# A change to a kernel

A Trainium2 kernel in raw Bass. Each change is traced through the code before it is run; then its result is given, and at the end why.

## The inputs

From the reference program:

~~~python
kernel_name = 'mk_early_fusion_d1_tok_img256_08f12c'
~~~

The reference program's inputs, by name, type and shape:

~~~text
x: float32 [8, 1, 224, 224]
txt: float32 [8, 77, 256]
L0_tok_W: float32 [256, 49]
L0_tok_b: float32 [256]
L0_tok_pos: float32 [1, 1024, 256]
L0_attn_Wq: float32 [256, 256]
L0_attn_bq: float32 [256]
L0_attn_Wk: float32 [256, 256]
L0_attn_bk: float32 [256]
L0_attn_Wv: float32 [256, 256]
L0_attn_bv: float32 [256]
L0_attn_Wo: float32 [256, 256]
L0_attn_bo: float32 [256]
L0_ffn_Wr: float32 [256, 8]
L0_ffn_br: float32 [8]
L0_ffn_W1: float32 [8, 256, 512]
L0_ffn_b1: float32 [8, 512]
L0_ffn_W2: float32 [8, 512, 256]
L0_ffn_b2: float32 [8, 256]
L0_ffn_gamma: float32 [256]
L0_ffn_beta: float32 [256]
~~~

## The kernel

This version passes the check below. Parts that the changes do not touch are left out, as marked.

~~~python
from contextlib import ExitStack
import concourse.bass as bass
from concourse import mybir
F32 = mybir.dt.float32
F32R = mybir.dt.float32r
U32 = mybir.dt.uint32
I32 = mybir.dt.int32
ALU = mybir.AluOpType
ACT = mybir.ActivationFunctionType
AX_X = mybir.AxisListType.X
AX_XY = mybir.AxisListType.XY
P = 128
NB = 8
IMG, PATCH = 224, 7
SIDE = IMG // PATCH
NIMG = SIDE * SIDE
PD = PATCH * PATCH
KD = 2 * PD
NTXT = 77
S = NIMG + NTXT
D = 256
DH = D // P
# ... lines 23 to 25 left out
NT = (S + P - 1) // P
TC = 3
NC = NT // TC
CW = TC * P
LASTR = S - (NT - 1) * P
LASTW = S - (NC - 1) * CW
SW = S // 3
SE = S + S % 2
VW = D + 2
# ... lines 35 to 38 left out
NIT = NIMG // P
NF = TOPK * FQ
# ... lines 41 to 43 left out
KR = RB + PD + 1
# ... lines 45 to 50 stand in the diff
        def sb(name, shape, dt=F32, into=ctx):
            return into.enter_context(nc.sbuf_tensor(name, shape, dt))
        def sem(name):
            return ctx.enter_context(nc.semaphore(name))
        zr = ExitStack()
        Z_r = sb("Z_r", [P, NB * NT, D], F32R, zr)
        zr.close()
        Z = sb("Z", [P, NB * NT, D])
# ... lines 59 to 70 left out
        vt = nc.dram_tensor("vt", (2, NTX, D), F32, kind="Internal").ap()
# ... lines 72 to 79 left out
        wl = ExitStack()
        wq_sb = sb("wq_sb", [P, DH, D], F32, wl)
        wk_sb = sb("wk_sb", [P, DH, D], F32, wl)
        wv_sb = sb("wv_sb", [P, DH, D], F32, wl)
        wo_sb = sb("wo_sb", [P, DH, D], F32, wl)
        woT = sb("woT", [P, DH, D], F32, wl)
# ... lines 86 to 92 left out
        txf = sb("txf", [P, NXT, D], F32, wl)
        A_f = sb("A_f", [P, DH, D], F32, wl)
# ... lines 95 to 102 stand in the diff
        EK_f = sb("EK_f", [P, DH, KR], F32, wl)
        EK_hi = sb("EK_hi", [P, DH, KR], F32R, wl)
        EK_lo = sb("EK_lo", [P, DH, KR], F32R, wl)
        mk5 = sb("mk5", [P, NXT], F32, wl)
        cst = sb("cst", [P, 1], F32, wl)
        qb = sb("qb", [P, 1], F32, wl)
        qm = sb("qm", [P, 1], F32, wl)
        tst = sb("tst", [P, NXT, 6], F32, wl)
        tmv = sb("tmv", [P, NXT, 2], F32, wl)
# ... lines 112 to 117 stand in the diff
        Q = sb("Q", [KR, 2, 4, CW], F32R, ph)
        buf = sb("buf", [P, 3, S], F32, ph)
# ... lines 120 to 122 left out
        XT_hi = sb("XT_hi", [P, DH, NTX], F32R, pl)
        XT_lo = sb("XT_lo", [P, DH, NTX], F32R, pl)
# ... lines 125 to 135 left out
        posb = sb("posb", [P, NIT, D], F32, ph)
        VP = sb("VP", [P, NIT, VW], F32, ph)
        stat = sb("stat", [KR, NIMG], F32, ph)
        vf = sb("vf", [P, TC, VW], F32, ph)
        Kf = sb("Kf", [KR, CW], F32, ph)
        pst = sb("pst", [KD, CW], F32R, ph)
        v_bias = sb("v_bias", [P, VW], F32, ph)
        wt_hi = sb("wt_hi", [KD, D], F32R, ph)
        wt_lo = sb("wt_lo", [KD, D], F32R, ph)
# ... lines 145 to 160 left out
        smax = sb("smax", [P, TC, 4], F32, ph)
        qk = sb("qk", [P, TC, 2], F32, ph)
        mask = sb("mask", [P, 2 * NIT], F32, ph)
# ... lines 164 to 195 left out
        ps = ctx.enter_context(nc.psum_tensor("ps", [P, 8, 512], F32))
        scores = ps[:, 0:3, 0:SW]
        T0, T1, T2, AUX, OB = 3, 4, 5, 6, 7
# ... lines 199 to 202 left out
        ld_wv = sem("ld_wv")
# ... lines 204 to 209 left out
        st_out = [sem(f"st_out{s}") for s in range(3)]
        tv_lo = sem("tv_lo")
        tv_out = [sem(f"tv_out{k}") for k in range(2)]
        t_ready = sem("t_ready")
# ... lines 214 to 224 stand in the diff
        ld_ffn = sem("ld_ffn")
# ... lines 226 to 237 left out
        su_pool = sem("su_pool")
        ld_bias = sem("ld_bias")
        tx_mv = sem("tx_mv")
        su_act = sem("su_act")
        vp_turned = sem("vp_turned")
        im1_hi = sem("im1_hi")
        su_pe = sem("su_pe")
# ... lines 245 to 253 left out
        r_done = sem("r_done")
        k_stat = sem("k_stat")
        ppr_done = sem("ppr_done")
# ... lines 257 to 280 left out
        k_mul = sem("k_mul")
# ... lines 282 to 293 left out
        quarter_act = sem("quarter_act")
# ... lines 295 to 298 left out
        vp_done = sem("vp_done")
        kt_ready = sem("kt_ready")
        kt_hi = sem("kt_hi")
        tv_f = sem("tv_f")
        tv_hi = sem("tv_hi")
# ... lines 304 to 312 stand in the diff
        r_a = sem("r_a")
        w1h_hid = sem("w1h_hid")
        f_ready = sem("f_ready")
        h_lod = sem("h_lod")
# ... lines 317 to 327 stand in the diff
        q_lo = sem("q_lo")
        v_lo = sem("v_lo")
        m_qk = sem("m_qk")
        v_sum = sem("v_sum")
# ... lines 332 to 334 left out
        rs_done = sem("rs_done")
# ... lines 336 to 354 left out
        def nrows(c, j):
            return LASTR if c == NC - 1 and j == TC - 1 else P
# ... lines 357 to 364 left out
        def z_at(t, r):
            return Z[0:r, bass.ds(t, 1), :].rearrange("p o d -> p (o d)")
# ... lines 367 to 372 left out
        def images(c):
            return min(TC, NIT - c * TC)
        def img_index(b, c, j):
            return b * NIT + c * TC + j
        def patches(b, lo=0, n=NIMG):
# ... lines 378 to 411 left out
        def steps(**named):
            at, n = {}, 0
            for name, count in named.items():
# ... lines 415 to 421 stand in the diff
        def tx_rows(k):
            return min(P, NTX - k * P)
# ... lines 424 to 432 left out
            return i // (NT - 1) * NT + i % (NT - 1) + 1
# ... lines 434 to 440 stand in the diff
        def _(sp):
# ... lines 442 to 444 left out
            def load_pos(k):
                n = NIT // 2
# ... lines 447 to 455 stand in the diff
            tokens = txt.rearrange("b p d -> (b p) d")
            full = NTX // P
            sp.dma_start(txf[:, 0:full, :], tokens[0:full * P, :].rearrange("(k p) d -> p k d", p=P)).then_inc(ld_txf, 16)
# ... lines 459 to 468 left out
            def write_piece(n):
# ... lines 470 to 481 left out
                sp.dma_start(pp[row:row + r, lo:lo + w], stage_at(n, w, r)).then_inc(st_out[n % 3], 16)
            def write_text(k):
# ... lines 484 to 490 stand in the diff
                row = NIMG + b * NTXT if i == NT - 1 else i * P
# ... lines 492 to 494 left out
                at = NIMG + b * NTXT
                sp.dma_start(buf[0:r, t % 3, NIMG:S], pp[row:row + r, at:at + NTXT]).then_inc(ld_pp[t % 3], 16)
            def load_text(b):
                rows = slice(b * NTXT, (b + 1) * NTXT)
                if not b:
# ... lines 500 to 553 stand in the diff
            sp.wait_ge(r_v, TOP_AT)
# ... lines 555 to 811 left out
        def _(act):
# ... lines 813 to 821 left out
            def stage(b, c):
                n = images(c) * P
                act.wait_ge(v_ready, img_index(b, c, 0))
                act.activation(pst[:, 0:n], patches(b, c * CW, n), ACT.Copy).then_inc(staged, 1)
            def copy_rstd(b, c, bank):
                w = images(c) * P
                act.wait_ge(r_ready, b * NC + c + 1)
                act.activation(r_at(b)[:, c * CW:c * CW + w], ps[:, bank, 0:w], ACT.Copy).then_inc(r_done, 1)
            def high_k(b, c):
                w = images(c) * P
                act.wait_ge(k_mul, b * NC + c + 1)
                act.wait_ge(k_stat, b * NC + c + 1)
                act.activation(k_at(0, b, c * CW, w), Kf[:, 0:w], ACT.Identity, bias=kb[0:KR]).then_inc(k_hi, 1)
            def high_q(b, c, bank):
                m = b * NC + c
                w = images(c) * P
                act.wait_ge(q_add, m + 1)
                act.activation(Q[:, 0, m % 4, 0:w], ps[0:KR, bank, 0:w], ACT.Copy).then_inc(q_hi, 1)
# ... lines 840 to 863 left out
            def high_g(i, g, w, banks):
                for hd in range(DH):
                    act.wait_ge(g_ready, DH * i + hd + 1)
                    act.activation(G_hi[:, g, hd, 0:w], ps[:, banks[hd], 0:w], ACT.Copy).then_inc(g_hi, 1)
            def piece(n, r, w):
                act.wait_ge(pp_ready, pieces_before(n) + 1)
                if n >= 3:
                    act.wait_ge(st_out[n % 3], 16 * (n // 3))
                act.activation(stage_at(n, w, r), ps[0:r, 2 * (n % 2), 0:w], ACT.Copy).then_inc(pp_a, 1)
# ... lines 873 to 885 left out
            def copy_VP(T, bank):
                act.wait_ge(vp_ready, T + 1)
                act.activation(VP[:, T, :], ps[:, bank, 0:VW], ACT.Copy).then_inc(vp_done, 1)
            def high_kt(i, bank, **how):
                act.wait_ge(kt_ready, i + 1)
                act.activation(kt_at(i, 0), ps[0:KR, bank, 0:NTX // 2], ACT.Identity, **how).then_inc(kt_hi, 1)
# ... lines 892 to 900 stand in the diff
                act.activation(wk_sb[:, h, :], wk_sb[:, h, :], ACT.Identity, bias=mqk[:, 1, h:h + 1]).then_inc(wqk_centred, 1)
            act.wait_ge(su_pe, PE_STEP["wot_turned"] + 1)
            act.activation(woT[:].rearrange("p h d -> p (h d)"), ps[:, 6, :], ACT.Copy).then_inc(su_act, 1)
# ... lines 904 to 944 left out
            for k in range(NXT):
                r = tx_rows(k)
                act.wait_ge(su_pool, POOL_STEP["tx_nm"] + k + 1)
                act.activation(txf[0:r, k, :], txf[0:r, k, :], ACT.Identity, bias=tnm[0:r, k:k + 1], scale=trs[0:r, k:k + 1]
# ... lines 949 to 954 stand in the diff
            act.wait_ge(stat_ready, 1)
            act.activation(stat[:, 0:512], ps[0:KR, 6, :], ACT.Copy).then_inc(stat_done, 1)
            act.wait_ge(stat_ready, 2)
# ... lines 958 to 1022 stand in the diff
                for j in range(TC):
                    for u in range(NC):
                        act.wait_ge(t_ready, NC * (t + j) + u + 1)
                        act.activation(PT_hi[:, TC * u:TC * (u + 1), :].rearrange("p a b -> p (a b)"),
                                       ps[:, TB[u], 0:CW], ACT.Copy).then_inc(t_hi, 1)
                    if j == 0:
                        if has_next:
# ... lines 1030 to 1041 stand in the diff
                    if j == 1 and has_next:
# ... lines 1043 to 1135 left out
        def _(dve):
            def piece(n, r, w):
                dve.wait_ge(pp_ready, pieces_before(n) + 2)
                if n >= 3:
                    dve.wait_ge(st_out[n % 3], 16 * (n // 3))
                dve.tensor_copy(stage_at(n, 2 * w, r)[:, w:2 * w], ps[0:r, 2 * (n % 2) + 1, 0:w]).then_inc(pp_d, 1)
# ... lines 1142 to 1150 left out
            def low_fold(i, g, w, banks):
                for hd in range(DH):
                    dve.wait_ge(g_hi, DH * i + hd + 1)
                    dve.tensor_tensor(G_lo[:, g, hd, 0:w], ps[:, banks[hd], 0:w], G_hi[:, g, hd, 0:w].bitcast(F32),
                                      ALU.subtract).then_inc(g_lo, 1)
# ... lines 1156 to 1169 left out
            def low_kt(i, bank, mul, add):
# ... lines 1171 to 1173 left out
                dve.tensor_scalar(tmp, ps[0:KR, bank, 0:NTX // 2], mul, add, ALU.mult, ALU.add).then_inc(kt_sum, 1)
                dve.wait_ge(kt_sum, i + 1)
# ... lines 1176 to 1203 stand in the diff
                for j in range(n):
                    dve.wait_ge(h_done, i + j + 1)
# ... lines 1206 to 1211 left out
            def static_q(b, c, bank):
                w = images(c) * P
                q = ps[0:RA + 2, bank, 0:w]
                dve.wait_ge(q_ready, b * NC + c + 1)
                dve.tensor_tensor(q, q, stat[0:RA + 2, c * CW:c * CW + w], ALU.add).then_inc(q_add, 1)
# ... lines 1217 to 1229 left out
            def low_q(b, c, bank):
# ... lines 1231 to 1235 left out
            def value_sum(b, c, j, bank):
                i = img_index(b, c, j)
                if b or c:
# ... lines 1239 to 1244 stand in the diff
                dve.wait_ge(rs1_done, b * NC + c + 1)
                dve.scalar_tensor_tensor(out=vf[:, j, :], in0=vf[:, j, :], scalar=rs1[:, c * TC + j:c * TC + j + 1],
                                         in1=v_bias[:], op0=ALU.mult, op1=ALU.add).then_inc(v_f, 1)
            def chunk_mask(b, c):
                m = b * NC + c
                n = images(c)
                at = (b % 2) * NIT + c * TC
# ... lines 1252 to 1258 left out
            def low_v(b, c, j):
                dve.wait_ge(v_hi, img_index(b, c, j) + 1)
                dve.tensor_tensor(v_at(1, b, c * TC + j, P), vf[:, j, 0:D], v_at(0, b, c * TC + j, P).bitcast(F32),
                                  ALU.subtract).then_inc(v_lo, 1)
# ... lines 1263 to 1273 left out
            def invert_sum(b, c, j):
# ... lines 1275 to 1277 left out
                dve.reciprocal(smax[0:r, j, 2:3], smax[0:r, j, 1:2]).then_inc(rinv_done, 1)
            def mask_sum(b, c, j):
                t = b * NT + c * TC + j
# ... lines 1281 to 1288 stand in the diff
                dve.wait_ge(rs_done, t + 1)
                dve.wait_ge(zb_ready, t + 1)
# ... lines 1291 to 1296 stand in the diff
# ... lines 1297 to 1375 left out
            dve.wait_ge(su_pe, PE_STEP["ws_ready"] + 1)
            dve.tensor_copy(wvs_hi[:], ps[0:KD, 5, 0:VW]).then_inc(su_dve, 1)
            dve.wait_ge(su_dve, DVE_STEP["ws_hi"] + 1)
# ... lines 1379 to 1444 stand in the diff
                for j in range(TC):
# ... lines 1446 to 1453 left out
# ... lines 1454 to 1471 stand in the diff
                        if more:
                            shift(*nxt(b, c), 0)
                        if has_next:
                            for k, bank in zip(range(1, images(c)), (T0, T1)):
                                value_sum(b + 1, c, k, bank)
                            chunk_mask(b + 1, c)
# ... lines 1478 to 1483 stand in the diff
                dve.wait_ge(w1_hid, TOPK * b + k + 1)
                dve.tensor_tensor(w1_lo[:, k].rearrange(v), w1_raw[:, k].rearrange(v),
                                  w1_hi[:, k].rearrange(v).bitcast(F32), ALU.subtract).then_inc(w1_lod, 1)
# ... lines 1487 to 1612 left out
        def _(pe):
            def turn(dst, src, rows):
                return pe.transpose(dst[:, 0:rows], src[0:rows], ident[0:rows, 0:rows])
            def three(dst, lhs, rhs):
# ... lines 1617 to 1621 left out
# ... lines 1622 to 1633 stand in the diff
                    T = c * TC + j
                    m = pe.matmul(ps[:, bank, j * P:(j + 1) * P], rs1[:, T:T + 1].to_broadcast([P, P]), ident[:],
                                  start=True, stop=True)
                m.then_inc(r_ready, 1)
            def keys(b, c, bank):
                w = images(c) * P
                pe.matmul(ps[0:RB, bank, 0:w], selk_hi[:], pst[:, 0:w], start=True, stop=False)
                pe.matmul(ps[0:RB, bank, 0:w], selk_lo[:], pst[:, 0:w], start=False, stop=True).then_inc(k_ready, 1)
            def queries(b, c, bank):
# ... lines 1643 to 1650 left out
            def values(b, c, j, bank):
                p = pst[:, j * P:(j + 1) * P]
                pe.matmul(ps[:, bank, 0:VW], p, wvs_hi[:], start=True, stop=False)
                pe.matmul(ps[:, bank, 0:VW], p, wvs_lo[:], start=False, stop=True).then_inc(v_ready, 1)
# ... lines 1655 to 1679 left out
            def attend(b, c, j, us=range(NC)):
                t = b * NT + c * TC + j
# ... lines 1682 to 1693 stand in the diff
# ... lines 1694 to 1718 left out
            def fold_g(g, X, lo, w, banks):
                for hd in range(DH):
                    three(ps[:, banks[hd], 0:w], [[A[:, h, hd * P:(hd + 1) * P] for h in range(DH)] for A in (A_hi, A_lo)],
                          [halves(Y, lo, w) for Y in X]).then_inc(g_ready, 1)
# ... lines 1723 to 1733 left out
            def pos_txt(T):
                pair(NIT + T, T // 4, (T % 4) * P, P, (XT_hi, XT_lo), NTX // 2)
            def txt_pos(k):
                pair(2 * NIT + 2 * k, k // 4, (k % 4) * P, tx_rows(k), (XP_hi, XP_lo), 512)
# ... lines 1738 to 1751 left out
            def pos_values(T, bank):
                value_of([halves(X, T * P, P) for X in (XP_hi, XP_lo)], P, bank).then_inc(vp_ready, 1)
# ... lines 1754 to 1756 left out
            def folded(bank, w, E, X, lo, done):
                three(ps[0:KR, bank, 0:w], [[W[:, h, :] for h in range(DH)] for W in E],
                      [halves(Y, lo, w) for Y in X]).then_inc(done, 1)
# ... lines 1760 to 1767 left out
            for ho in range(DH):
                for he in range(DH):
# ... lines 1770 to 1775 stand in the diff
                    m = pe.matmul(ps[:, 5, hd * D:(hd + 1) * D], wq_sb[:, he, hd * P:(hd + 1) * P], wk_sb[:, he, :],
# ... lines 1777 to 1781 left out
# ... lines 1782 to 1794 stand in the diff
                    m = pe.transpose(ps[:, 6, he * D + ho * P:he * D + (ho + 1) * P],
# ... lines 1796 to 1878 left out
            folded(6, 512, (E_hi, E_lo), (XP_hi, XP_lo), 0, stat_ready)
# ... lines 1880 to 1982 stand in the diff
                n = images(c)
# ... lines 1984 to 2135 left out
~~~

## The check

Each version is built for the chip and then run in the instruction-level simulator with its race detector on. The run must end, and the outputs must be finite and agree with the reference within bounds. A version can fail by a data race, a semaphore race, a deadlock, NaN or inf, wrong values, a read of memory that it has not written, or a refusal by the build. The simulator fills memory that was never written with NaN and refuses most reads of bytes that still belong to an earlier tile.

## Change 1, to the kernel above

~~~diff
--- before.py
+++ after.py
@@ -45,6 +45,7 @@
 NTX = NB * NTXT
 NXT = (NTX + P - 1) // P
 PIECES = 2 * NIT + 2 * NXT
+SPARE = 96
 NG1 = SIDE // 4
 def build(nc, x, txt, Wt, bt, pos, Wq, bq, Wk, bk, Wv, bv, Wo, bo, Wr, br, W1, b1, W2, b2, gamma, beta, out):
     with ExitStack() as ctx:
@@ -95,8 +96,6 @@
         At_f = sb("At_f", [P, DH, D], F32, wl)
         A_hi = sb("A_hi", [P, DH, D], F32R, wl)
         A_lo = sb("A_lo", [P, DH, D], F32R, wl)
-        WV_hi = sb("WV_hi", [P, DH, VW], F32R, wl)
-        WV_lo = sb("WV_lo", [P, DH, VW], F32R, wl)
         E_f = sb("E_f", [P, DH, KR], F32, wl)
         E_hi = sb("E_hi", [P, DH, KR], F32R, wl)
         E_lo = sb("E_lo", [P, DH, KR], F32R, wl)
@@ -112,6 +111,10 @@
         tve = sb("tve", [P, NXT], F32, wl)
         trs = sb("trs", [P, NXT], F32, wl)
         tnm = sb("tnm", [P, NXT], F32, wl)
+        tqk = sb("tqk", [P, 2], F32, wl)
+        spare = sb("spare", [P, SPARE], F32, wl)
+        WV_hi = sb("WV_hi", [P, DH, VW], F32R, wl)
+        WV_lo = sb("WV_lo", [P, DH, VW], F32R, wl)
         wl.close()
         V0 = sb("V0", [P, 2, NT, D], F32R, ph)
         K0 = sb("K0", [KR, 2, SE], F32R, ph)
@@ -214,11 +217,12 @@
         ld_pp = [sem(f"ld_pp{s}") for s in range(3)]
         im1_lo = sem("im1_lo")
         s_ready = sem("s_ready")
+        kq_in = sem("kq_in")
         o_ready = sem("o_ready")
-        kq_in = sem("kq_in")
         vt_in = sem("vt_in")
         kt_lo = sem("kt_lo")
         kq_out = sem("kq_out")
+        g_lo = sem("g_lo")
         tv_mask = sem("tv_mask")
         mk_out = sem("mk_out")
         x2s_ready = sem("x2s_ready")
@@ -304,9 +308,9 @@
         su_dve = sem("su_dve")
         wqk_centred = sem("wqk_centred")
         tx_norm = sem("tx_norm")
+        quarter_dve = sem("quarter_dve")
         stat_ready = sem("stat_ready")
         stat_done = sem("stat_done")
-        quarter_dve = sem("quarter_dve")
         t_hi = sem("t_hi")
         w1_hid = sem("w1_hid")
         xf_hid = sem("xf_hid")
@@ -317,11 +321,10 @@
         gelu_done = sem("gelu_done")
         h_hid = sem("h_hid")
         xp_lo = sem("xp_lo")
-        g_lo = sem("g_lo")
         lay_lo = sem("lay_lo")
         kt_sum = sem("kt_sum")
+        tv_ready = sem("tv_ready")
         tv_qk = sem("tv_qk")
-        tv_ready = sem("tv_ready")
         h_ready = sem("h_ready")
         h_done = sem("h_done")
         k_ready = sem("k_ready")
@@ -415,7 +418,7 @@
                 at[name] = n
                 n += count
             return at
-        PE_STEP = steps(wot_turned=1, a_ready=1, wv_folded=1, at_ready=1, wtt_ready=1, cols_ready=1, aw_ready=1, sel_ready=1, cm_ready=1, brow_ready=1, ws_ready=1)
+        PE_STEP = steps(wot_turned=1, wv_folded=1, a_ready=1, at_ready=1, wtt_ready=1, cols_ready=1, aw_ready=1, sel_ready=1, cm_ready=1, brow_ready=1, ws_ready=1)
         ACT_STEP = steps(wot_done=1, a_hi=1, a_copied=1, fold_done=1, at_copied=1, cols_done=1, e_hi=2, cm_copied=1, vb_done=2, wv_hi=1)
         DVE_STEP = steps(mq_sum=2, mq_done=1, a_lo=1, wt_first=1, wt_done=1, e_done=6, e_lo=2, sel_hi=2, sel_done=2, kb_done=2, wv_lo=1, ws_hi=1, ws_done=1)
         POOL_STEP = steps(c_zero=2, c_ident=1, c_fold=1, c_e=2, c_tx=1, c_clear=7, c_sel=3, c_bbc=4, tx_ve=1, tx_rs=2, tx_nm=5, centred=1, posb_done=2, br_neg=1)
@@ -434,7 +437,10 @@
         def kt_at(i, lo):
             return KT[:, 2 * i + lo, :]
         def tv_at(k, lo, r):
-            return Z_r[0:r, 2 * (k % 2) + lo, :]
+            return Z_r[0:r, (4 + k % 4) * NT + 6 + lo, :]
+        def tvf_at(k, r):
+            t = (4 + k % 4) * NT + 4
+            return Z[0:r, t:t + 2, :].rearrange("p t d -> p (t d)")[:, 0:VW]
         TOP_AT = 9
         block = ctx.enter_context(nc.Block())
         @block.sync
@@ -447,9 +453,9 @@
                 sp.dma_start(posb[:, k * n:(k + 1) * n, :],
                              pos[0, k * n * P:(k + 1) * n * P, :].rearrange("(t p) d -> p t d", p=P)).then_inc(ld_pos[k], 16)
             sp.dma_start(wo_sb[:], Wo.rearrange("(h p) d -> p h d", p=P)).then_inc(ld_wo, 16)
+            sp.dma_start(wv_sb[:], Wv.rearrange("(h p) d -> p h d", p=P)).then_inc(ld_wv, 16)
             load_pos(0)
             load_pos(1)
-            sp.dma_start(wv_sb[:], Wv.rearrange("(h p) d -> p h d", p=P)).then_inc(ld_wv, 16)
             for twice in range(2):
                 sp.dma_start(wt_sb[:, :, twice, :], Wt.rearrange("(h p) k -> p h k", p=P)).then_inc(ld_wt, 16)
             load_image(0)
@@ -484,7 +490,7 @@
                 r = tx_rows(k)
                 sp.wait_ge(tv_lo, k + 1)
                 for lo in range(2):
-                    sp.dma_start(vt[lo, k * P:k * P + r, :], tv_at(k, lo, r).bitcast(F32)).then_inc(tv_out[k % 2], 16)
+                    sp.dma_start(vt[lo, k * P:k * P + r, :], tv_at(k, lo, r).bitcast(F32)).then_inc(tv_out[min(k, 1)], 16)
             def load_pairs(t):
                 b, i = t // NT, t % NT
                 r = LASTR if i == NT - 1 else P
@@ -500,54 +506,70 @@
                     sp.wait_ge(im1_lo, 4)
                 if b:
                     sp.wait_ge(s_ready, (b - 1) * NT + 2 * TC)
-                    sp.wait_ge(o_ready, (b - 1) * NT)
                 for lo in range(2):
                     sp.dma_start(k_at(lo, b, NIMG, NTXT).bitcast(F32), kq[2 + lo, :, rows]).then_inc(kq_in, 16)
                     sp.dma_start(Q[:, lo, (b * NC + 2) % 4, 2 * P:2 * P + NTXT].bitcast(F32), kq[lo, :, rows]
                                  ).then_inc(kq_in, 16)
+            def load_text_v(b):
+                rows = slice(b * NTXT, (b + 1) * NTXT)
+                if b:
+                    sp.wait_ge(o_ready, (b - 1) * NT)
+                for lo in range(2):
                     sp.dma_start(v_at(lo, b, NT - 1, NTXT).bitcast(F32), vt[lo, rows, :]).then_inc(vt_in, 16)
-            for n in range(11):
-                write_piece(n)
-            for i in range(4):
+            def write_kt(i):
                 sp.wait_ge(kt_lo, i + 1)
                 cols = slice((i % 2) * NTX // 2, (i % 2 + 1) * NTX // 2)
                 for lo in range(2):
                     sp.dma_start(kq[2 * (i // 2) + lo, :, cols], kt_at(i, lo).bitcast(F32)).then_inc(kq_out, 16)
-            for n in range(11, 18):
+            for n in range(11):
+                write_piece(n)
+            write_kt(0)
+            write_kt(1)
+            write_piece(11)
+            write_piece(12)
+            write_kt(2)
+            write_kt(3)
+            for n in range(13, 17):
+                write_piece(n)
+            sp.wait_ge(st_out[0], 16 * 6)
+            sp.wait_ge(st_out[1], 16 * 5)
+            sp.wait_ge(st_out[2], 16 * 5)
+            sp.wait_ge(g_lo, 8)
+            load_pairs(0)
+            load_pairs(1)
+            write_piece(17)
+            sp.wait_ge(kq_out, 16 * 8)
+            load_text(0)
+            for n in range(18, 22):
                 write_piece(n)
             write_text(0)
-            write_piece(18)
-            write_piece(19)
+            write_piece(22)
             write_text(1)
-            write_piece(20)
+            write_piece(23)
             write_text(2)
+            write_piece(24)
             write_text(3)
-            write_piece(21)
             write_text(4)
             sp.wait_ge(tv_mask, NXT)
             full = NTX // P
             with nc.allow_non_contiguous_dma("a mask of 616 tokens, once"):
                 sp.dma_start(mt[0:full * P, :].rearrange("(k p) o -> p (k o)", p=P), mk5[:, 0:full]).then_inc(mk_out, 16)
                 sp.dma_start(mt[full * P:NTX, :], mk5[0:NTX - full * P, full:full + 1]).then_inc(mk_out, 16)
-                sp.wait_ge(mk_out, 32)
+            write_piece(25)
+            load_pairs(2)
+            sp.wait_ge(tv_out[0], 32)
+            sp.wait_ge(tv_out[1], 32 * (NXT - 1))
+            load_text_v(0)
+            sp.wait_ge(mk_out, 32)
+            with nc.allow_non_contiguous_dma("a mask of 616 tokens, once"):
                 sp.dma_start(maskt[0:NTXT, :], mt.rearrange("(b p) o -> p (b o)", p=NTXT)).then_inc(mk_out, 16)
-            sp.wait_ge(st_out[0], 16 * 6)
-            sp.wait_ge(st_out[1], 16 * 5)
-            sp.wait_ge(st_out[2], 16 * 5)
-            for t in range(3):
-                load_pairs(t)
-            sp.wait_ge(kq_out, 16 * 8)
-            sp.wait_ge(tv_out[0], 96)
-            sp.wait_ge(tv_out[1], 64)
-            load_text(0)
-            for n in range(22, PIECES):
-                write_piece(n)
             for s in range(3):
                 sp.wait_ge(st_out[s], 16 * ((PIECES - 1 - s) // 3 + 1))
             for t in range(3, NB * NT):
                 load_pairs(t)
                 if t % NT == NT - 1 and t + 1 < NB * NT:
                     load_text(t // NT + 1)
+                    load_text_v(t // NT + 1)
             sp.wait_ge(x2s_ready, 1)
             sp.dma_start(gamma_row[:], gamma.partition_broadcast(P)).then_inc(ld_ffn, 16)
             sp.dma_start(beta_row[:], beta.partition_broadcast(P)).then_inc(ld_ffn, 16)
@@ -892,9 +914,9 @@
             def high_tv(k):
                 r = tx_rows(k)
                 act.wait_ge(tv_f, k + 1)
-                if k >= 2:
-                    act.wait_ge(tv_out[k % 2], 32 * (k // 2))
-                act.activation(tv_at(k, 0, r), vf[0:r, k % TC, 0:D], ACT.Copy).then_inc(tv_hi, 1)
+                if k == 4:
+                    act.wait_ge(tv_out[0], 32)
+                act.activation(tv_at(k, 0, r), tvf_at(k, r)[:, 0:D], ACT.Copy).then_inc(tv_hi, 1)
             act.wait_ge(ld_k, 16)
             act.wait_ge(su_dve, DVE_STEP["mq_done"] + 1)
             for h in range(DH):
@@ -949,6 +971,9 @@
                                ).then_inc(tx_norm, 1)
             take_quarter(3)
             piece(7, P, 512)
+            act.wait_ge(quarter_dve, 2)
+            act.wait_ge(quarter_act, 2)
+            stage(0, 0)
             for k, (bank, at) in enumerate(((6, 0), (6, D), (7, 0), (7, D), (4, 0))):
                 high_text(k, bank, at)
             piece(8, P, NTX // 2)
@@ -958,65 +983,65 @@
             act.activation(stat[:, 512:1024], ps[0:KR, 7, :], ACT.Copy).then_inc(stat_done, 1)
             piece(9, P, NTX // 2)
             act.wait_ge(su_dve, DVE_STEP["kb_done"] + 2)
-            high_kt(0, 4, scale=qm[0:KR], bias=qb[0:KR])
-            high_kt(1, 5, scale=qm[0:KR], bias=qb[0:KR])
             piece(10, P, NTX // 2)
+            high_kt(0, 6, scale=qm[0:KR], bias=qb[0:KR])
+            high_kt(1, 7, scale=qm[0:KR], bias=qb[0:KR])
+            piece(11, P, NTX // 2)
+            high_g(2, 0, 512, (6, 7))
+            piece(12, P, NTX // 2)
+            copy_rstd(0, 0, 4)
             high_kt(2, 6, bias=kb[0:KR])
             high_kt(3, 7, bias=kb[0:KR])
-            piece(11, P, NTX // 2)
-            high_g(2, 0, 512, (4, 5))
-            piece(12, P, NTX // 2)
+            piece(13, P, NTX // 2)
+            act.wait_ge(im1_lo, 4)
+            high_q(0, 0, 4)
+            high_k(0, 0)
+            piece(14, P, NTX // 2)
             copy_VP(0, 6)
             copy_VP(1, 7)
-            piece(13, P, NTX // 2)
-            copy_VP(2, 4)
-            copy_VP(3, 5)
-            piece(14, P, NTX // 2)
-            copy_VP(4, 6)
-            copy_VP(5, 7)
             piece(15, P, NTX // 2)
-            high_g(3, 1, NTX - 512, (4, 5))
-            copy_VP(6, 6)
-            copy_VP(7, 7)
+            high_g(3, 1, NTX - 512, (6, 7))
             def txt_piece(n):
                 k = (n - 2 * NIT) // 2
                 piece(n, tx_rows(k), 512 if n % 2 == 0 else tx_span(k)[1])
             txt_piece(16)
+            copy_VP(2, 6)
+            copy_VP(3, 7)
             txt_piece(17)
-            high_tv(0)
-            txt_piece(18)
-            txt_piece(19)
-            high_tv(1)
-            txt_piece(20)
-            high_tv(2)
-            high_tv(3)
-            txt_piece(21)
-            high_tv(4)
-            act.wait_ge(tv_out[0], 96)
-            act.wait_ge(tv_out[1], 64)
-            def first_chunk(c, bR, bQ):
-                copy_rstd(0, c, bR)
-                high_k(0, c)
-                high_q(0, c, bQ)
-            act.wait_ge(quarter_dve, 2)
-            act.wait_ge(im1_lo, 4)
-            stage(0, 0)
-            txt_piece(22)
-            first_chunk(0, 7, 5)
-            txt_piece(23)
             for j in range(TC):
                 split_v(0, 0, j)
             stage(0, 1)
-            txt_piece(24)
-            first_chunk(1, 4, 6)
-            txt_piece(25)
+            txt_piece(18)
+            copy_VP(4, 6)
+            copy_VP(5, 7)
+            txt_piece(19)
+            copy_VP(6, 6)
+            copy_VP(7, 7)
+            txt_piece(20)
+            copy_rstd(0, 1, 4)
+            txt_piece(21)
+            high_q(0, 1, 4)
+            high_k(0, 1)
+            high_tv(0)
+            txt_piece(22)
+            high_tv(1)
+            txt_piece(23)
             for j in range(TC):
                 split_v(0, 1, j)
             stage(0, 2)
-            first_chunk(2, 4, 6)
+            high_tv(2)
+            txt_piece(24)
+            high_tv(3)
+            copy_rstd(0, 2, 5)
+            high_tv(4)
+            txt_piece(25)
+            high_q(0, 2, 5)
+            high_k(0, 2)
             split_v(0, 2, 0)
             split_v(0, 2, 1)
             exp_tile(0, 0, 0)
+            act.wait_ge(tv_out[0], 32)
+            act.wait_ge(tv_out[1], 32 * (NXT - 1))
             def body(b, c, has_next):
                 t = b * NT + c * TC
                 more = has_next or c < NC - 1
@@ -1030,12 +1055,12 @@
                             stage(b + 1, c)
                     if j == 1 and has_next:
                         copy_rstd(b + 1, c, AUX)
-                        high_q(b + 1, c, T1)
                     if j < TC - 1:
                         exp_tile(b, c, j + 1)
                     elif more:
                         exp_tile(*nxt(b, c), 0)
                     if j == 1 and has_next:
+                        high_q(b + 1, c, T1)
                         high_k(b + 1, c)
                     if j < 2 and t + j >= 2 and (t + j - 2) % NT:
                         scaled_x2(t + j - 2)
@@ -1176,28 +1201,27 @@
                 dve.tensor_tensor(kt_at(i, 1), tmp, kt_at(i, 0).bitcast(F32), ALU.subtract).then_inc(kt_lo, 1)
             def text_value(k, bank):
                 r = tx_rows(k)
-                if k >= TC:
-                    dve.wait_ge(tv_lo, k - 2)
-                    dve.wait_ge(tv_qk, k - 2)
+                tv = tvf_at(k, r)
+                if k == 4:
+                    dve.wait_ge(tv_lo, 1)
                 dve.wait_ge(tv_ready, k + 1)
-                dve.tensor_tensor(vf[0:r, k % TC, :], ps[0:r, bank, 0:VW], v_bias[0:r, :], ALU.add).then_inc(tv_f, 1)
+                dve.tensor_tensor(tv, ps[0:r, bank, 0:VW], v_bias[0:r, :], ALU.add).then_inc(tv_f, 1)
                 dve.wait_ge(tv_f, k + 1)
                 if k:
                     dve.wait_ge(tv_mask, k)
-                dve.tensor_scalar(qk[0:r, 0, :], vf[0:r, k % TC, D:D + 2], 0.0, None, ALU.not_equal).then_inc(tv_qk, 1)
+                dve.tensor_scalar(tqk[0:r, :], tv[:, D:D + 2], 0.0, None, ALU.not_equal).then_inc(tv_qk, 1)
                 dve.wait_ge(tv_qk, k + 1)
-                dve.tensor_tensor(mk5[0:r, k:k + 1], qk[0:r, 0, 0:1], qk[0:r, 0, 1:2], ALU.mult).then_inc(tv_mask, 1)
+                dve.tensor_tensor(mk5[0:r, k:k + 1], tqk[0:r, 0:1], tqk[0:r, 1:2], ALU.mult).then_inc(tv_mask, 1)
             def low_tv(k):
                 r = tx_rows(k)
                 dve.wait_ge(tv_hi, k + 1)
-                dve.tensor_tensor(tv_at(k, 1, r), vf[0:r, k % TC, 0:D], tv_at(k, 0, r).bitcast(F32), ALU.subtract
+                dve.tensor_tensor(tv_at(k, 1, r), tvf_at(k, r)[:, 0:D], tv_at(k, 0, r).bitcast(F32), ALU.subtract
                                   ).then_inc(tv_lo, 1)
-            def add_tokens(b, c, banks):
-                for j in range(images(c)):
-                    i = img_index(b, c, j)
-                    dve.wait_ge(h_ready, i + 1)
-                    dve.tensor_tensor(z_at(b * NT + c * TC + j, P), ps[:, banks[j], 0:D], posb[:, c * TC + j, :], ALU.add
-                                      ).then_inc(h_done, 1)
+            def add_token(b, c, j, bank, at=0):
+                i = img_index(b, c, j)
+                dve.wait_ge(h_ready, i + 1)
+                dve.tensor_tensor(z_at(b * NT + c * TC + j, P), ps[:, bank, at:at + D], posb[:, c * TC + j, :], ALU.add
+                                  ).then_inc(h_done, 1)
             def moments(b, c):
                 i = img_index(b, c, 0)
                 n = images(c)
@@ -1239,6 +1263,8 @@
                     m = b * NC + c
                     dve.wait_ge(v_lo, img_index(b, c, 0))
                     dve.wait_ge(m_qk, m)
+                if b == 0:
+                    dve.wait_ge(vp_done, i + 1)
                 dve.wait_ge(v_ready, i + 1)
                 dve.tensor_tensor(vf[:, j, :], ps[:, bank, 0:VW], VP[:, c * TC + j, :], ALU.add).then_inc(v_sum, 1)
                 dve.wait_ge(v_sum, i + 1)
@@ -1281,8 +1307,10 @@
                 r = nrows(c, j)
                 at = (b % 2) * NIT + c * TC + j
                 mk = maskt[0:r, b:b + 1] if r < P else mask[:, at:at + 1]
+                if r < P and b == 0:
+                    dve.wait_ge(mk_out, 48)
                 dve.wait_ge(rinv_done, t + 1)
-                dve.tensor_tensor(smax[0:r, j, 3:4], mk, smax[0:r, j, 2:3], ALU.mult).then_inc(rs_done, 1)
+                dve.tensor_scalar(smax[0:r, j, 3:4], smax[0:r, j, 2:3], mk, None, ALU.mult).then_inc(rs_done, 1)
             def finish(b, c, j):
                 t = b * NT + c * TC + j
                 r = nrows(c, j)
@@ -1291,6 +1319,9 @@
                 dve.wait_ge(o_ready, t + 1)
                 dve.scalar_tensor_tensor(out=z_at(t, r), in0=ps[0:r, OB, 0:D], scalar=smax[0:r, j, 3:4],
                                          in1=z_at(t, r), op0=ALU.mult, op1=ALU.add).then_inc(o_done, 1)
+            def moments2(b, c, j):
+                t = b * NT + c * TC + j
+                r = nrows(c, j)
                 dve.wait_ge(o_done, t + 1)
                 dve.bn_stats(st2[0:r, j, :], z_at(t, r)).then_inc(st2_done, 1)
                 if t >= TC:
@@ -1379,66 +1410,73 @@
             dve.tensor_tensor(wvs_lo[:], ps[0:KD, 5, 0:VW], wvs_hi[:].bitcast(F32), ALU.subtract).then_inc(su_dve, 1)
             piece(8, P, NTX // 2)
             piece(9, P, NTX // 2)
+            dve.wait_ge(su_pool, POOL_STEP["posb_done"] + 2)
+            def embedded(c):
+                dve.wait_ge(h_ready, c * TC + 2)
+                for j in range(images(c)):
+                    add_token(0, c, j, 4 + j // 2, (j % 2) * D)
+                moments(0, c)
+            embedded(0)
+            piece(10, P, NTX // 2)
             dve.wait_ge(su_dve, DVE_STEP["kb_done"] + 2)
-            low_kt(0, 4, qm[0:KR], qb[0:KR])
-            low_kt(1, 5, qm[0:KR], qb[0:KR])
-            piece(10, P, NTX // 2)
+            low_kt(0, 6, qm[0:KR], qb[0:KR])
+            low_kt(1, 7, qm[0:KR], qb[0:KR])
+            piece(11, P, NTX // 2)
+            low_fold(2, 0, 512, (6, 7))
+            piece(12, P, NTX // 2)
             low_kt(2, 6, 1.0, kb[0:KR])
             low_kt(3, 7, 1.0, kb[0:KR])
-            piece(11, P, NTX // 2)
-            low_fold(2, 0, 512, (4, 5))
-            for n in range(12, 16):
-                piece(n, P, NTX // 2)
-            low_fold(3, 1, NTX - 512, (4, 5))
+            piece(13, P, NTX // 2)
+            scaled_k(0, 0, 5)
+            static_q(0, 0, 4)
+            piece(14, P, NTX // 2)
+            low_q(0, 0, 4)
+            low_k(0, 0)
+            piece(15, P, NTX // 2)
+            low_fold(3, 1, NTX - 512, (6, 7))
             piece(16, P, 512)
+            value_sum(0, 0, 0, 5)
+            value_sum(0, 0, 1, 4)
+            value_sum(0, 0, 2, 5)
+            chunk_mask(0, 0)
+            piece(18, P, 512)
+            for j in range(TC):
+                low_v(0, 0, j)
+            embedded(1)
+            piece(20, P, 512)
+            scaled_k(0, 1, 5)
+            static_q(0, 1, 4)
             text_value(0, 6)
+            low_q(0, 1, 4)
+            low_k(0, 1)
+            piece(22, P, 512)
+            text_value(1, 7)
             low_tv(0)
-            piece(18, P, 512)
-            text_value(1, 7)
+            value_sum(0, 1, 0, 5)
+            value_sum(0, 1, 1, 4)
             low_tv(1)
-            piece(20, P, 512)
+            value_sum(0, 1, 2, 5)
+            chunk_mask(0, 1)
             text_value(2, 6)
+            for j in range(TC):
+                low_v(0, 1, j)
+            embedded(2)
+            piece(24, tx_rows(4), 512)
+            low_tv(2)
             text_value(3, 7)
-            low_tv(2)
+            text_value(4, 6)
             low_tv(3)
-            text_value(4, 6)
             low_tv(4)
-            dve.wait_ge(tv_out[0], 96)
-            dve.wait_ge(tv_out[1], 64)
-            def first_chunk(c, bK, bQ, bV):
-                static_q(0, c, bQ)
-                scaled_k(0, c, bK)
-                low_k(0, c)
-                low_q(0, c, bQ)
-                for j in range(images(c)):
-                    value_sum(0, c, j, bV[j])
-                chunk_mask(0, c)
-                for j in range(images(c)):
-                    low_v(0, c, j)
-            dve.wait_ge(su_pool, POOL_STEP["posb_done"] + 2)
-            add_tokens(0, 0, (4, 5, 6))
-            moments(0, 0)
-            piece(22, P, 512)
-            first_chunk(0, 4, 5, (6, 7, 4))
-            add_tokens(0, 1, (5, 6, 7))
-            moments(0, 1)
-            piece(24, tx_rows(4), 512)
-            first_chunk(1, 5, 6, (7, 4, 5))
-            add_tokens(0, 2, (6, 7))
-            moments(0, 2)
-            static_q(0, 2, 6)
-            scaled_k(0, 2, 5)
+            scaled_k(0, 2, 4)
+            static_q(0, 2, 5)
+            low_q(0, 2, 5)
             low_k(0, 2)
-            low_q(0, 2, 6)
             value_sum(0, 2, 0, 7)
             value_sum(0, 2, 1, 4)
             shift(0, 0, 0)
             chunk_mask(0, 2)
             low_v(0, 2, 0)
             low_v(0, 2, 1)
-            dve.wait_ge(mk_out, 48)
-            for s in range(3):
-                dve.wait_ge(st_out[s], 16 * ((PIECES - 1 - s) // 3 + 1))
             def body(b, c, has_next):
                 t = b * NT + c * TC
                 more = has_next or c < NC - 1
@@ -1454,18 +1492,24 @@
                     if j == 0:
                         shift(b, c, 1)
                         if has_next:
-                            add_tokens(b + 1, c, (AUX, T0, T1))
+                            if b == 0 and c == 0:
+                                for s in range(3):
+                                    dve.wait_ge(st_out[s], 16 * ((PIECES - 1 - s) // 3 + 1))
+                            for k in range(images(c)):
+                                add_token(b + 1, c, k, (AUX, T0, T1)[k])
                             moments(b + 1, c)
                     if j == 1:
+                        shift(b, c, 2)
                         finish(b, c, 0)
                         if has_next:
                             static_q(b + 1, c, T1)
-                        shift(b, c, 2)
+                            scaled_k(b + 1, c, T0)
+                        moments2(b, c, 0)
                         if has_next:
-                            scaled_k(b + 1, c, T0)
                             low_q(b + 1, c, T1)
                             low_k(b + 1, c)
                         finish(b, c, 1)
+                        moments2(b, c, 1)
                         if has_next:
                             value_sum(b + 1, c, 0, AUX)
                     if j == 2:
@@ -1478,6 +1522,7 @@
                             for k in range(images(c)):
                                 low_v(b + 1, c, k)
                         finish(b, c, 2)
+                        moments2(b, c, 2)
             batches(dve, body)
             def low_w1(b, k):
                 v = "p a b -> p (a b)"
@@ -1622,12 +1667,12 @@
                 return m
             def halves(X, lo, n):
                 return [X[:, h, lo:lo + n] for h in range(DH)]
-            def embed(b, T, bank):
+            def embed(b, T, bank, at=0):
                 c, j = T // TC, T % TC
                 pe.wait_ge(staged, b * NC + c + 1)
                 p = pst[:, j * P:(j + 1) * P]
-                pe.matmul(ps[:, bank, 0:D], p, wt_hi[:], start=True, stop=False)
-                pe.matmul(ps[:, bank, 0:D], p, wt_lo[:], start=False, stop=True).then_inc(h_ready, 1)
+                pe.matmul(ps[:, bank, at:at + D], p, wt_hi[:], start=True, stop=False)
+                pe.matmul(ps[:, bank, at:at + D], p, wt_lo[:], start=False, stop=True).then_inc(h_ready, 1)
             def spread_rstd(b, c, bank):
                 pe.wait_ge(rs1_done, b * NC + c + 1)
                 for j in range(images(c)):
@@ -1682,12 +1727,13 @@
                 r = nrows(c, j)
                 if c == 0 and j == 0:
                     pe.wait_ge(v_lo, NIT * (b + 1))
-                    pe.wait_ge(vt_in, 32 * (b + 1))
                 if j == 1:
                     pe.wait_ge(o_done, t)
                 n = 3 * TC * us[0]
                 for u in us:
                     pe.wait_ge(t_lo, NC * t + u + 1)
+                    if c == 0 and j == 0 and u == NC - 1:
+                        pe.wait_ge(vt_in, 32 * (b + 1))
                     for kt in range(u * TC, (u + 1) * TC):
                         kr = LASTR if kt == NT - 1 else P
                         for PT, lo in ((PT_hi, 0), (PT_hi, 1), (PT_lo, 0)):
@@ -1770,6 +1816,13 @@
                     m = pe.transpose(ps[:, 6, he * D + ho * P:he * D + (ho + 1) * P],
                                      wo_sb[:, ho, he * P:(he + 1) * P], ident[:])
             m.then_inc(su_pe, 1)
+            pe.wait_ge(ld_wv, 16)
+            pe.wait_ge(su_act, ACT_STEP["wot_done"] + 1)
+            for hd in range(DH):
+                for he in range(DH):
+                    m = pe.matmul(ps[:, 7, hd * D:(hd + 1) * D], wv_sb[:, he, hd * P:(hd + 1) * P], woT[:, he, :],
+                                  start=(he == 0), stop=(he == DH - 1))
+            m.then_inc(su_pe, 1)
             pe.wait_ge(wqk_centred, 4)
             for hd in range(DH):
                 for he in range(DH):
@@ -1782,13 +1835,6 @@
             pe.wait_ge(ld_pos[1], 16)
             turn_pos(2)
             turn_pos(3)
-            pe.wait_ge(ld_wv, 16)
-            pe.wait_ge(su_act, ACT_STEP["wot_done"] + 1)
-            for hd in range(DH):
-                for he in range(DH):
-                    m = pe.matmul(ps[:, 7, hd * D:(hd + 1) * D], wv_sb[:, he, hd * P:(hd + 1) * P], woT[:, he, :],
-                                  start=(he == 0), stop=(he == DH - 1))
-            m.then_inc(su_pe, 1)
             pe.wait_ge(su_act, ACT_STEP["a_copied"] + 1)
             for ho in range(DH):
                 for he in range(DH):
@@ -1880,103 +1926,105 @@
             folded(7, 512, (E_hi, E_lo), (XP_hi, XP_lo), 512, stat_ready)
             pos_txt(1)
             pe.wait_ge(su_dve, DVE_STEP["ws_done"] + 1)
-            folded(4, NTX // 2, (E_hi, E_lo), (XT_hi, XT_lo), 0, kt_ready)
-            folded(5, NTX // 2, (E_hi, E_lo), (XT_hi, XT_lo), NTX // 2, kt_ready)
+            embed(0, 0, 4)
+            embed(0, 1, 4, D)
+            embed(0, 2, 5)
             pos_txt(2)
             pe.wait_ge(stat_done, 2)
+            folded(6, NTX // 2, (E_hi, E_lo), (XT_hi, XT_lo), 0, kt_ready)
+            folded(7, NTX // 2, (E_hi, E_lo), (XT_hi, XT_lo), NTX // 2, kt_ready)
+            pos_txt(3)
+            pe.wait_ge(kt_lo, 2)
+            fold_g(0, (XT_hi, XT_lo), 0, 512, (6, 7))
+            pos_txt(4)
+            pe.wait_ge(h_done, 2)
+            spread_rstd(0, 0, 4)
+            pe.wait_ge(g_lo, 6)
             folded(6, NTX // 2, (EK_hi, EK_lo), (XT_hi, XT_lo), 0, kt_ready)
             folded(7, NTX // 2, (EK_hi, EK_lo), (XT_hi, XT_lo), NTX // 2, kt_ready)
-            pos_txt(3)
-            pe.wait_ge(kt_lo, 2)
-            fold_g(0, (XT_hi, XT_lo), 0, 512, (4, 5))
-            pos_txt(4)
+            pos_txt(5)
+            pe.wait_ge(h_done, 3)
+            keys(0, 0, 5)
+            pe.wait_ge(r_done, 1)
+            queries(0, 0, 4)
+            pos_txt(6)
             pe.wait_ge(su_dve, DVE_STEP["wv_lo"] + 1)
             pe.wait_ge(kt_lo, 4)
             pos_values(0, 6)
             pos_values(1, 7)
-            pos_txt(5)
-            pe.wait_ge(g_lo, 6)
-            pos_values(2, 4)
-            pos_values(3, 5)
-            pos_txt(6)
+            pos_txt(7)
             pe.wait_ge(vp_done, 2)
+            fold_g(1, (XT_hi, XT_lo), 512, NTX - 512, (6, 7))
+            txt_pos(0)
+            pe.wait_ge(g_lo, 8)
+            pos_values(2, 6)
+            pos_values(3, 7)
+            pe.wait_ge(k_mul, 1)
+            values(0, 0, 0, 5)
+            txt_txt(0)
+            pe.wait_ge(q_lo, 1)
+            values(0, 0, 1, 4)
+            pe.wait_ge(v_sum, 1)
+            values(0, 0, 2, 5)
+            txt_pos(1)
+            pe.wait_ge(vp_done, 4)
             pos_values(4, 6)
             pos_values(5, 7)
-            pos_txt(7)
-            pe.wait_ge(vp_done, 4)
-            fold_g(1, (XT_hi, XT_lo), 512, NTX - 512, (4, 5))
+            pe.wait_ge(v_sum, 2)
+            embed(0, 3, 4)
+            embed(0, 4, 4, D)
+            pe.wait_ge(v_sum, 3)
+            embed(0, 5, 5)
+            txt_txt(1)
             pe.wait_ge(vp_done, 6)
             pos_values(6, 6)
             pos_values(7, 7)
-            txt_pos(0)
-            txt_txt(0)
+            txt_pos(2)
+            pe.wait_ge(h_done, 5)
+            spread_rstd(0, 1, 4)
+            txt_txt(2)
+            pe.wait_ge(h_done, 6)
+            keys(0, 1, 5)
+            pe.wait_ge(r_done, 2)
+            queries(0, 1, 4)
             pe.wait_ge(vp_done, 7)
             txt_values(0, 6)
-            txt_pos(1)
-            txt_txt(1)
+            txt_pos(3)
             pe.wait_ge(vp_done, 8)
             txt_values(1, 7)
-            pe.wait_ge(g_lo, 8)
-            txt_pos(2)
+            pe.wait_ge(k_mul, 2)
+            values(0, 1, 0, 5)
+            pe.wait_ge(q_lo, 2)
+            values(0, 1, 1, 4)
+            txt_txt(3)
+            pe.wait_ge(v_sum, 4)
+            values(0, 1, 2, 5)
             pe.wait_ge(tv_f, 1)
             txt_values(2, 6)
+            pe.wait_ge(v_sum, 5)
+            embed(0, 6, 4)
+            embed(0, 7, 4, D)
+            txt_pos(4)
             pe.wait_ge(tv_f, 2)
             txt_values(3, 7)
-            txt_txt(2)
             pe.wait_ge(tv_f, 3)
             txt_values(4, 6)
-            pe.wait_ge(tv_f, 5)
-            for j, bank in enumerate((4, 5, 6)):
-                embed(0, j, bank)
-            txt_pos(3)
-            spread_rstd(0, 0, 7)
-            pe.wait_ge(h_done, 2)
-            keys(0, 0, 4)
-            queries(0, 0, 5)
-            txt_txt(3)
-            pe.wait_ge(h_done, 3)
-            values(0, 0, 0, 6)
-            pe.wait_ge(r_done, 1)
-            values(0, 0, 1, 7)
-            pe.wait_ge(k_mul, 1)
-            values(0, 0, 2, 4)
-            pe.wait_ge(q_lo, 1)
-            embed(0, 3, 5)
-            pe.wait_ge(v_sum, 1)
-            embed(0, 4, 6)
-            pe.wait_ge(v_sum, 2)
-            embed(0, 5, 7)
-            txt_pos(4)
-            pe.wait_ge(v_sum, 3)
-            spread_rstd(0, 1, 4)
-            pe.wait_ge(h_done, 5)
-            keys(0, 1, 5)
-            queries(0, 1, 6)
+            pe.wait_ge(v_sum, 6)
+            spread_rstd(0, 2, 5)
             txt_txt(4)
-            pe.wait_ge(h_done, 6)
-            values(0, 1, 0, 7)
-            pe.wait_ge(r_done, 2)
-            values(0, 1, 1, 4)
-            pe.wait_ge(k_mul, 2)
-            values(0, 1, 2, 5)
-            pe.wait_ge(q_lo, 2)
-            embed(0, 6, 6)
-            pe.wait_ge(v_sum, 4)
-            embed(0, 7, 7)
-            pe.wait_ge(v_sum, 5)
-            spread_rstd(0, 2, 4)
-            pe.wait_ge(v_sum, 6)
-            keys(0, 2, 5)
             pe.wait_ge(h_done, 8)
-            queries(0, 2, 6)
+            keys(0, 2, 4)
+            pe.wait_ge(r_done, 3)
+            queries(0, 2, 5)
+            pe.wait_ge(tv_f, 4)
             values(0, 2, 0, 7)
-            pe.wait_ge(r_done, 3)
+            pe.wait_ge(k_mul, 3)
             values(0, 2, 1, 4)
             pe.wait_ge(pp_a, PIECES)
             pe.wait_ge(pp_d, dve_pieces(PIECES - 1))
             scores_of(0, 0, 0)
             pe.wait_ge(v_sum, NIT)
-            pe.wait_ge(q_lo, 3)
+            pe.wait_ge(tv_f, NXT)
             def body(b, c, has_next):
                 t = b * NT + c * TC
                 more = has_next or c < NC - 1
~~~

### Trace

1. The diff, in order.
- Adds `SPARE`, `tqk` and `spare`; moves `WV_hi`/`WV_lo` to the end of `wl`.
- Reorders semaphore declarations; swaps `wv_folded` and `a_ready` in `PE_STEP`.
- Moves `tv_at` and adds `tvf_at` in Z, batches 4 to 7; issues the `wv_sb` load earlier.
- Redistributes `tv_out`; splits `load_text`; reorders the queue on `sp`.
- Reorders ACT setup (`stage`, `high_kt`, `copy_VP`, chunks), then `exp_tile` against `high_q`.
- On DVE, changes `text_value`, `add_token`, the `vp_done` and `mk_out` waits, `mask_sum`, `moments2` and the order.
- On PE, adds an offset to `embed`, delays the `vt_in` wait, folds WV earlier and reassigns banks 4 to 7.

2. Sizes. S is 1101, NT 9, NC 3, NIT 8, NXT 5 and PIECES 26. `tvf_at` covers tiles 4 and 5 of batches 4 to 7, and 258 of those 512 elements fit. `tv_at` covers tiles 6 and 7. The largest index is 7*9+7 = 70, below 72. The PSUM add in `text_value` writes a `tvf_at` region, and every later reader of that sum waits on `tv_f`.

3. Is reuse at k=4 guarded? It shares its slot with k=0. DVE has `dve.wait_ge(tv_lo, 1)`, which follows ACT's read through `tv_hi`. ACT has `act.wait_ge(tv_out[0], 32)`. With `tv_out[min(k, 1)]`, semaphore 0 gets exactly two increments of 16, so 32 means both DMAs of k=0 landed. Semaphore 1 gets eight, total 128, and is waited only at `32 * (NXT - 1)`. `low_tv(4)` follows `tv_hi` 5, hence ACT's wait. `tqk` is rewritten only after `tv_mask` k. No intermediate DMA count is trusted.

4. Can the early pair loads see incomplete rows? They need pieces 0, 1, 8 and 9, all within pieces 0 to 15. The waits 96, 80 and 80 are six, five and five pieces. Piece 16 also increments `st_out[1]` and is issued before the wait, so could it supply part of the 80? ACT's `piece(16)` first waits `16 * (16 // 3)` = 80, so piece 13 has landed before 16 exists. The count is sound.

5. The kq and mask traffic. Four `write_kt` calls give eight increments, matching `sp.wait_ge(kq_out, 16 * 8)` before `load_text(0)`. The mask transposition follows `mk_out` 32, and DVE waits 48 before its first text row. `attend` waits `vt_in` at u=2, before kt 6 to 8, and only kt 8 holds text.

6. WV fold. The order of PE's increments is now wot, wv, a, and names resolve through `steps`. PE waits `ld_wv` and `wot_done`; ACT's `wot_done` needs only centring and wo turning, so no cycle forms. Bank 7 is now held across `turn_pos`. The old code ran `turn_pos(3)` and then wrote bank 7 with no wait on a turn's reader, which suggests other banks there, although the `turn_pos` body is left out.

7. First chunk in PSUM. Embeds 0 and 1 share bank 4 at offsets 0 and 256. The second `first_mm` clears bits of the whole bank, but the first sum is already complete, and the Trainium skill's PSUM page says data is not cleared. Would DVE read bank 4 while PE writes its second half? `dve.wait_ge(h_ready, c * TC + 2)` gives 2, 5 and 8, each after the second embed in bank 4.
`spread_rstd(0,0,4)` waits `h_done` 2; `queries` waits `r_done` 1; `values(0,0,1,4)` waits `q_lo` 1; `embed(0,3,4)` waits `v_sum` 2. Bank 5 passes through `h_done` 3, `k_mul` 1, `v_sum` 1 and `v_sum` 3. Banks 6 and 7 pass through `stat_done`, `kt_lo` 2, `g_lo` 6, `kt_lo` 4, `vp_done` 2, `g_lo` 8, then `vp_done` and `tv_f`.

8. Last chunk. Bank 5 takes rstd after `v_sum` 6 and queries after `r_done` 3. Bank 4 takes keys after `h_done` 8, then values after `k_mul` 3. Bank 7 takes values after `tv_f` 4. The removed `q_lo` 3 wait guarded the queries bank. On DVE, `low_q(0,2,5)` precedes both value sums, so `v_sum` 8 follows it on that queue; the PSUM page states that VectorE's queue is strict FIFO. ACT's read of bank 5 precedes `low_q` through `q_hi`. This closes.

9. Deadlock over the interleaving. The middle trip: PE issues txt_pos(2) (piece 20), then spread 1; ACT takes piece 20, then `copy_rstd(0,1,4)`, then 21. DVE takes piece 20, then scales, adds, runs `text_value(0)`, then `low_q`. ACT's `high_q` waits `q_add`, already issued. `high_tv(1)` before piece 23 needs `tv_f` 2, issued after DVE's piece 22. `low_tv(1)` needs `tv_hi` 2, issued before ACT's piece 23.
`embed(0,6)` needs staged 3, after split_v of chunk 1, whose value sums depend on values already issued. `high_tv(4)` needs SP's `write_text(0)`, which stands before piece 22's store. SP's `write_kt(2)` precedes store 13, and DVE and ACT reach kt 2 and 3 before piece 13. No cycle appears.

10. The loop. `shift(b,c,2)` now precedes `finish(b,c,0)`, and ACT's `exp_tile` precedes `high_q`. This would hang if PE issued scores 2 after attend 1, which waits `o_done`. `shift(b,c,1)` already sits in slot 0 before `finish(b,c,0)`, so scores run one tile ahead of attends. The PE body is left out, so this rests on that pattern. `moments2` still waits `o_done`. In `mask_sum`, `mk` is a [r,1] fp32 pointer scalar, legal for `tensor_scalar`. Stage space is protected by the `st_out` waits before batch 1's first `add_token`. Value sums of batch 0 wait `vp_done` i+1.

11. The overlay of `wl` under `ph` is the hard question. `buf` has three slots of 4404 bytes; WV takes 4128. `load_pairs(0)` and `load_pairs(1)` run while WV is still live, and `load_pairs(2)` after `write_piece(25)`. Piece 25 is `txt_txt(4)`, which PE issues after `txt_values(4, 6)`, so slot 2 is loaded once WV is dead. The `g_lo` 8 wait similarly retires A before slots 0 and 1. This placement fits WV lying in slot 2, with `spare` as the shim.
Do `mk5` and `tqk`, a few hundred bytes lower, fall under slot 1, written early? Or under slot 2, whose load precedes the wait on `mk_out` 32? Either would be a race. The sizes at lines 86 to 92 and the value of KR are left out, so no address can be formed; the printed lines do not show an overlap.

12. Weighing. Printed semaphores, counts and banks close. The riskiest new access is `load_pairs` over retired `wl` bytes, closed for A by `sp.wait_ge(g_lo, 8)` and for WV by `write_piece(25)`; `mk5` remains unproved. If it fails, a data race there would come first. The forecast leans towards a pass.

Verdict before the run: it passes the check (chance of passing: 64 in 100).

### Result

The version failed with a data race.

~~~text
RaceCondition: Single-core race (core 0)
READ(buf) without proper synchronization with prior op WRITE(mk5) which is DVE instruction #160, but this READ is only synchronized with DVE instructions through #158.
Prior Instruction I-5893 : DVE TensorTensor wait:S[tv_qk]>=4 out=[dt.float32@mk5_set+3:[[5, 128], [1, 1]]] in=[dt.float32@tqk_set:[[2, 128], [1, 1]], dt.float32@tqk_set+1:[[2, 128], [1, 1]]] op=AluOpType.mult  update:S[tv_mask]++1
Current Instruction I-1168 :  PL TensorTensor wait:S[ld_pp1]>=32 out=[dt.float32@buf_set+1101:[[3303, 128], [1, 1024]]] in=[dt.float32@buf_set+1101:[[3303, 128], [1, 1024]], dt.float32@R0_set:[[1024, 128], [1, 1024]]] op=AluOpType.mult  update:S[ppr_done]++1
~~~

## Trying a fix

Step 11 raised this overlap but left it open. Pool instruction I-1168 reads 1024 columns of `buf` from word 1101, slot 1, waiting only `ld_pp1` 32. DVE instruction #160 writes `mk5` word 3, the mask of k=3, so `mk5` lies under that slot. The change moved `load_pairs(1)` ahead of `text_value`; `g_lo` 8 retires nothing of the mask work. From `mk5` to `tqk` is 63 words unpadded, so `tqk` very likely lies in slot 1 too. A repair needs bytes outside `buf` until `mk_out` 32. Delaying the load would undo the early start. `tvf_at` fills 258 of 512 words, leaving columns 2 to 255 of tile 5 free there; batch 4's serve both. Same-sized pads in `wl` keep `WV_hi` and `WV_lo` in place.

~~~diff
--- before.py
+++ after.py
@@ -103,5 +103,6 @@
         EK_hi = sb("EK_hi", [P, DH, KR], F32R, wl)
         EK_lo = sb("EK_lo", [P, DH, KR], F32R, wl)
-        mk5 = sb("mk5", [P, NXT], F32, wl)
+        pad_m = sb("pad_m", [P, NXT], F32, wl)
+        mk5 = Z[:, 4 * NT + 5, 8:8 + NXT]
         cst = sb("cst", [P, 1], F32, wl)
         qb = sb("qb", [P, 1], F32, wl)
@@ -112,5 +113,6 @@
         trs = sb("trs", [P, NXT], F32, wl)
         tnm = sb("tnm", [P, NXT], F32, wl)
-        tqk = sb("tqk", [P, 2], F32, wl)
+        pad_q = sb("pad_q", [P, 2], F32, wl)
+        tqk = Z[:, 4 * NT + 5, 16:18]
         spare = sb("spare", [P, SPARE], F32, wl)
         WV_hi = sb("WV_hi", [P, DH, VW], F32R, wl)
~~~

Both scratch views leave `buf`, the `wl` layout stays byte for byte, and no count changes. Columns 8 to 12 and 16 to 17 miss the two that `tvf_at` uses in tile 5. Batch 4's tokens overwrite them during batch 3, after DVE has waited `mk_out` 48. The risks are a left-out user of those columns, a left-out use of `mk5`, and a later race that the first one hid, for instance over other retired `wl` bytes. Chance of passing: 76 in 100.

The patched version passed the check.

The run reported no race, and the patched version agreed with the reference within the bounds; it was not run on a chip. The patch cures the fault and keeps the early loads, at the cost of two unused pads. "A repair needs bytes outside `buf`" is too strong: a slot loaded only after `mk_out` 32 would also serve. That columns 2 to 255 are "free there" was a guess at left-out lines.

## Why change 1 failed

The rule, from the message, is that a read must be ordered after an earlier write of the same bytes. Before the change the three `load_pairs` calls stood after `sp.wait_ge(tv_mask, NXT)` and `sp.wait_ge(mk_out, 32)`, so the mask was complete and read out first.

Data on a chip could be harmed (not run). A late DVE write would replace a loaded pair value. The Trainium skill's overview page calls unsynchronised concurrent access to the same memory a real hazard.

The trace in hindsight. Step 11 reached the place, asked whether `mk5` falls under slot 1, and stopped at "no address can be formed". Relative distances were enough to make it likely.

Its own account has WV, 4128 bytes, in slot 2 of 4404, which leaves 276 bytes of play. In the failing order `mk5`, `cst`, `qb`, `qm`, `tst`, `tmv`, the three `NXT` columns, `tqk` and `spare` take 20+12+120+40+60+8+384 = 644 bytes before WV, without padding. That exceeds 276, so `mk5` likely falls in slot 1; `tqk`, 392 bytes below WV, likely does too. The patched version moves both into Z.

The step also said that either slot "would be a race", yet step 12 leaned towards a pass. Step 5 checked the mask traffic without noticing that two loads had moved ahead of both mask waits.

To carry over. When a load into overlaid memory is moved earlier, check every small tensor of the old scope that shares its bytes, not only the large ones, for a last use that the load is not ordered after. Where base addresses are missing, measure distances from a neighbour whose slot is known.
